# A change to a kernel

A Trainium2 kernel in raw Bass. Each change is traced through the code before it is run; then its result is given, and at the end why.

## The inputs

From the reference program:

~~~python
kernel_name = 'mk_lm_tower_d2_tok_ids1024_r4_1094bd'
~~~

The reference program's inputs, by name, type and shape:

~~~text
x: int32 [8, 256]
mask_BS_i1_0: int32 [8, 256]
L0_tok_emb: float32 [28, 256]
L0_tok_pca_lookup: float32 [28, 20]
L0_tok_proj_w: float32 [20, 256]
L0_tok_proj_b: float32 [256]
L0_tok_fus_w: float32 [512, 256]
L0_tok_fus_b: float32 [256]
L0_tok_ln_g: float32 [256]
L0_tok_ln_b: float32 [256]
L0_attn_wq: float32 [256, 256]
L0_attn_aq: float32 [16, 256]
L0_attn_bq: float32 [256, 16]
L0_attn_wk: float32 [256, 256]
L0_attn_ak: float32 [16, 256]
L0_attn_bk: float32 [256, 16]
L0_attn_wv: float32 [256, 256]
L0_attn_av: float32 [16, 256]
L0_attn_bv: float32 [256, 16]
L0_attn_wo: float32 [256, 256]
L0_attn_ao: float32 [16, 256]
L0_attn_bo: float32 [256, 16]
L0_ffn_w_gate: float32 [704, 256]
L0_ffn_w_up: float32 [704, 256]
L0_ffn_w_down: float32 [256, 704]
L1_attn_w_qkv: float32 [256, 3072]
L1_attn_b_qkv: float32 [3072]
L1_attn_w_out: float32 [1024, 256]
L1_attn_b_out: float32 [256]
L1_attn_ln_gamma: float32 [256]
L1_attn_ln_beta: float32 [256]
L1_ffn_Wqkv: float32 [6, 256, 3072]
L1_ffn_q_scale: float32 [6, 64]
L1_ffn_k_scale: float32 [6, 64]
L1_ffn_Wo: float32 [6, 1024, 256]
L1_ffn_ln_g: float32 [6, 256]
L1_ffn_ln_b: float32 [6, 256]
L1_ffn_W1: float32 [6, 256, 1364]
L1_ffn_b1: float32 [6, 1364]
L1_ffn_W2: float32 [6, 682, 256]
L1_ffn_b2: float32 [6, 256]
~~~

## The kernel

This version passes the check below. Parts that the changes do not touch are left out, as marked.

~~~python
from contextlib import ExitStack
import numpy as np
import concourse.bass as bass
from concourse import mybir
F32 = mybir.dt.float32
I32 = mybir.dt.int32
ALU = mybir.AluOpType
ACT = mybir.ActivationFunctionType
AX = mybir.AxisListType
P = 128
B, S, D = 8, 256, 256
KD = D // P
PAD = S + 1
SLOTS = B + 1
H, HD = 16, 64
INNER = H * HD
HG = 4
NG = H // HG
GW = HG * HD
QT = S // P
# ... lines 21 to 27 left out
BLK = 16
# ... lines 29 to 31 left out
def wait(eng, sem, value):
    if isinstance(value, int) and value <= 0:
        return
    eng.wait_ge(sem, value)
class Phase:
    def __init__(self, nc, name):
        self.nc, self.name, self.stack, self.sems = nc, name, ExitStack(), []
    def sb(self, name, shape, dt=F32):
        return self.stack.enter_context(self.nc.sbuf_tensor(f"{self.name}_{name}", shape, dt))
    def psum(self, name, shape, dt=F32):
        return self.stack.enter_context(self.nc.psum_tensor(f"{self.name}_{name}", shape, dt))
    def sem(self, name):
        s = self.stack.enter_context(self.nc.semaphore(f"{self.name}_{name}"))
        self.sems.append(s)
        return s
# ... lines 47 to 51 left out
def tokens(x, k, b, n=1, shift=False):
    v = x[:, k, :].rearrange("p (b t) -> p b t", t=PAD)
    at = 0 if shift and k == 1 else 1
    return v[:, bass.ds(b, n), at:at + S]
def layer_norm(nc, name, src, dst, ones, eps, shift=False, gamma=None, beta=None):
    ph = Phase(nc, name)
    sq = ph.sb("sq", [P, KD, B * S])
    std = ph.sb("std", [P, B * S])
    stats = ph.psum("stats", [P, B, 2, S])
    mean_ready, centred, squared = ph.sem("mean_ready"), ph.sem("centred"), ph.sem("squared")
    var_ready, std_ready, rstd_ready = ph.sem("var_ready"), ph.sem("std_ready"), ph.sem("rstd_ready")
    scaled = ph.sem("scaled")
    def psum_at(b, which):
        return stats[:, bass.ds(b, 1), which, :].rearrange("p a t -> p (a t)")
    with nc.Block() as block:
        @block.tensor
        def _(pe):
            with pe.Fori(0, B) as b:
                for k in range(KD):
                    mm = pe.matmul(psum_at(b, 0), ones[:, :], tokens(src, k, b, 1, shift).rearrange("p a t -> p (a t)"),
                                   start=(k == 0), stop=(k == KD - 1))
                mm.then_inc(mean_ready, 1)
            with pe.Fori(0, B) as b:
                pe.wait_ge(squared, b + 1)
                for k in range(KD):
                    mm = pe.matmul(psum_at(b, 1), ones[:, :], sq[:, k, bass.ds(b * S, S)],
                                   start=(k == 0), stop=(k == KD - 1))
                mm.then_inc(var_ready, 1)
        @block.scalar
        def _(act):
            with act.Fori(0, B) as b:
                act.wait_ge(centred, b + 1)
                for k in range(KD):
                    op = act.activation(sq[:, k, bass.ds(b * S, S)], tokens(dst, k, b).rearrange("p a t -> p (a t)"),
                                        ACT.Square)
                op.then_inc(squared, 1)
            with act.Fori(0, B) as b:
                act.wait_ge(var_ready, b + 1)
                act.activation(std[:, bass.ds(b * S, S)], psum_at(b, 1), ACT.Sqrt, bias=eps[:, :]).then_inc(std_ready, 1)
            if gamma is not None:
                with act.Fori(0, B) as b:
                    act.wait_ge(scaled, b + 1)
                    for k in range(KD):
                        view = tokens(dst, k, b).rearrange("p a t -> p (a t)")
                        act.activation(view, view, ACT.Identity, bias=beta[:, k:k + 1], scale=gamma[:, k:k + 1])
        @block.vector
        def _(dve):
            with dve.Fori(0, B) as b:
                dve.wait_ge(mean_ready, b + 1)
                for k in range(KD):
                    op = dve.tensor_tensor(tokens(dst, k, b).rearrange("p a t -> p (a t)"),
                                           tokens(src, k, b, 1, shift).rearrange("p a t -> p (a t)"),
                                           psum_at(b, 0), ALU.subtract)
                op.then_inc(centred, 1)
            with dve.Fori(0, B) as b:
                dve.wait_ge(std_ready, b + 1)
                s = std[:, bass.ds(b * S, S)]
                dve.reciprocal(s, s).then_inc(rstd_ready, 1)
                dve.wait_ge(rstd_ready, b + 1)
                for k in range(KD):
                    view = tokens(dst, k, b).rearrange("p a t -> p (a t)")
                    op = dve.tensor_tensor(view, view, s, ALU.mult)
                op.then_inc(scaled, 1)
    ph.close()
def attention(nc, name, kind, src, res, w_in, w_out, ident, mask, scale, keys, bias_in, bias_out,
              cos, sin, expo, loads):
# ... lines 118 to 124 stand in the diff
    q_t = ph.sb("q_t", [P, 2, 2, S])
    k_t = ph.sb("k_t", [P, 2, 2, S])
    v_sb = ph.sb("v_sb", [P, 2, QT, GW])
    probs = ph.sb("probs", [P, 4, QT, S])
# ... lines 129 to 144 stand in the diff
    score_full, score_free, max_ready = ph.sem("score_full"), ph.sem("score_free"), ph.sem("max_ready")
# ... lines 146 to 158 stand in the diff
        return [(kt, qt) for qt in range(QT) for kt in range(QT)
                if keys[qt][0] < (kt + 1) * P and keys[qt][1] > kt * P]
    with nc.Block() as block:
# ... lines 162 to 169 stand in the diff
                if part < 2:
                    for k in range(KD):
                        w = w_in[:, k, 0:2 * INNER].rearrange("p (s n) -> p s n", s=2)[:, :, g * GW:(g + 1) * GW]
                        mm = pe.matmul(bank, xs[:, k, part * P:(part + 1) * P], w, start=(k == 0), stop=(k == KD - 1))
                else:
                    for t in range(QT):
                        for k in range(KD):
                            mm = pe.matmul(bank[:, t * GW:(t + 1) * GW], xs[:, k, t * P:(t + 1) * P],
                                           w_in[:, k, 2 * INNER + g * GW:2 * INNER + (g + 1) * GW],
                                           start=(k == 0), stop=(k == KD - 1))
                mm.then_inc(proj_full, 1)
            def turn(src_tiles, fill):
                wait(pe, turn_free, fill)
# ... lines 183 to 194 stand in the diff
                    wait(pe, turn_free, k_fill(G) + 1)
                wait(pe, score_free, N - 1)
                r = slice((j % 2) * HD, (j % 2 + 1) * HD)
                for qt in range(QT):
                    a, z = keys[qt]
                    mm = pe.matmul(score_ps[:, j % 2, qt, a:z], q_t[r, g % 2, j // 2, qt * P:(qt + 1) * P],
                                   k_t[r, g % 2, j // 2, a:z], start=True, stop=True)
                mm.then_inc(score_full, 1)
            def turn_probs(N, j):
                wait(pe, exp_done, N + 1)
                wait(pe, pt_ready, N)
                for kt, qt in blocks():
                    mm = pe.transpose(probs_t_ps[:, kt, qt * P:(qt + 1) * P], probs[:, j, qt, kt * P:(kt + 1) * P], ident[:, :])
                mm.then_inc(pt_full, 1)
# ... lines 209 to 271 stand in the diff
            body(B, forward=False)
# ... lines 273 to 286 stand in the diff
                dst = (q_t, k_t)[which][:, g % 2, :, :]
                act.activation(dst, turn_ps[:, :, :], ACT.Copy).then_inc(turn_free, 1)
# ... lines 289 to 299 stand in the diff
                wait(act, val_done, N - 1)
                if len(blocks()) == QT * QT:
                    op = act.activation(probs_t[:, j % 2, :, :], probs_t_ps[:, :, :], ACT.Copy)
                else:
                    act.activation(probs_t[:, j % 2, 0, :], probs_t_ps[:, 0, :], ACT.Copy)
                    op = act.activation(probs_t[:, j % 2, 1, P:S], probs_t_ps[:, 1, P:S], ACT.Copy)
# ... lines 306 to 348 stand in the diff
            body(B, forward=False)
        @block.vector
        def _(dve):
            def maxima(N, j):
                wait(dve, score_full, N + 1)
                wait(dve, pt_full, N - 3)
                dve.sem_inc(dve_hold, 1)
                for qt in range(QT):
                    a, z = keys[qt]
                    op = dve.tensor_tensor_reduce(probs[:, j, qt, a:z], score_ps[:, j % 2, qt, a:z], mask[:, qt, a:z],
                                                  1.0, -3e38, ALU.add, ALU.max, row_max[:, j, qt:qt + 1])
                op.then_inc(score_free, 1)
# ... lines 361 to 382 stand in the diff
                    op = dve.tensor_tensor(view(qk_rot[:, t, :])[:, :, :, lo:lo + half], view(bank)[:, :, :, other:other + half],
# ... lines 384 to 467 stand in the diff
        @block.sync
        def _(sp):
            for n, (dst, source) in enumerate(loads):
                sp.dma_start(dst, source).then_inc(loaded, 16)
            wait(sp, loaded, 16 * len(loads))
    ph.close()
def feed_forward(nc, name, src, res, w1, b1, w2, b2, loads):
    ph = Phase(nc, name)
    CH = 2 * S
    gate = ph.sb("gate", [P, 2, CH])
    hid = ph.sb("hid", [P, FT, CH])
    up_ps = ph.psum("up_ps", [P, 2, 2, CH])
    down_ps = ph.psum("down_ps", [P, 2, KD, CH])
    up_full, gate_ready, hid_ready = ph.sem("up_full"), ph.sem("gate_ready"), ph.sem("hid_ready")
    down_full, res_done, loaded = ph.sem("down_full"), ph.sem("res_done"), ph.sem("loaded")
    width = [min(P, FF - m * P) for m in range(FT)]
    with nc.Block() as block:
        @block.tensor
        def _(pe):
            def up(c, m):
                wait(pe, hid_ready, FT * c + m - 1)
                for part in (0, 1):
                    for k in range(KD):
                        mm = pe.matmul(up_ps[0:width[m], m % 2, part, :].rearrange("p (b t) -> p b t", t=S),
                                       w1[:, k, part * FF + m * P:part * FF + m * P + width[m]],
                                       tokens(src, k, 2 * c, 2), start=(k == 0), stop=(k == KD - 1))
                mm.then_inc(up_full, 1)
            def down(c, parity, m):
                wait(pe, hid_ready, FT * c + m + 1)
                if m == 0:
                    wait(pe, res_done, c - 1)
                for n in range(KD):
                    mm = pe.matmul(down_ps[:, parity, n, :], w2[0:width[m], m, n * P:(n + 1) * P], hid[0:width[m], m, :],
                                   start=(m == 0), stop=(m == FT - 1))
                if m == FT - 1:
                    mm.then_inc(down_full, 1)
            def body(c, parity):
                for m in range(FT + 2):
                    if m < FT:
                        up(c, m)
                    if m >= 2:
                        down(c, parity, m - 2)
            body(0, 0)
            body(1, 1)
            with pe.Fori(1, B // 4) as c:
                body(2 * c, 0)
                body(2 * c + 1, 1)
        @block.scalar
        def _(act):
            def body(c):
                for m in range(FT):
                    wait(act, up_full, FT * c + m + 1)
                    wait(act, hid_ready, FT * c + m - 1)
# ... lines 521 to 526 left out
        def _(dve):
            def add(c, parity):
                wait(dve, down_full, c + 1)
                for n in range(KD):
                    r = tokens(res, n, 2 * c, 2)
                    op = dve.scalar_tensor_tensor(r, down_ps[:, parity, n, :].rearrange("p (b t) -> p b t", t=S),
                                                  b2[:, n:n + 1], r, ALU.add, ALU.add)
                op.then_inc(res_done, 1)
            def body(c, parity):
                for m in range(FT):
# ... lines 537 to 540 left out
                    dve.scalar_tensor_tensor(hid[0:w, m, :], up_ps[0:w, m % 2, 0, :], b1[0:w, m:m + 1],
                                             gate[0:w, m % 2, :], ALU.add, ALU.mult).then_inc(hid_ready, 1)
                add(c, parity)
# ... lines 544 to 549 left out
        def _(sp):
            for dst, source in loads:
                sp.dma_start(dst, source).then_inc(loaded, 16)
            wait(sp, loaded, 16 * len(loads))
    ph.close()
def token_features(nc, consts, dram, emb, pca, proj, proj_b, fus, fus_b, dst, loads):
    ph = Phase(nc, "tok")
    CH = 2 * S
# ... lines 558 to 565 left out
    look_ps = ph.psum("look_ps", [P, KD + 1, CH])
    proj_ps = ph.psum("proj_ps", [P, KD, CH])
    fus_ps = ph.psum("fus_ps", [P, KD, CH])
    got_ids, loaded, zeroed, step = ph.sem("got_ids"), ph.sem("loaded"), ph.sem("zeroed"), ph.sem("step")
    looked, kept, windowed, projected = ph.sem("looked"), ph.sem("kept"), ph.sem("windowed"), ph.sem("projected")
    biased, fused, stored, added = ph.sem("biased"), ph.sem("fused"), ph.sem("stored"), ph.sem("added")
    chunk = lambda x, c: x[:, bass.ds(c * CH, CH)]
    with nc.Block() as block:
        @block.sync
        def _(sp):
            sp.dma_start(ids[:, :], dram["x"].unsqueeze(0).broadcast_to([V, B * S])).then_inc(got_ids, 16)
            sp.dma_start(mask_i[:, :], dram["mask"].unsqueeze(0).broadcast_to([PCA, B * S])).then_inc(got_ids, 16)
            for d, source in loads:
                sp.dma_start(d, source).then_inc(loaded, 16)
            wait(sp, loaded, 16 * len(loads))
        @block.vector
        def _(dve):
# ... lines 583 to 589 left out
            dve.tensor_tensor(length[:, :, :], mask[:, :, 0:S], mask[:, :, 1:S + 1], ALU.add).then_inc(step, 1)
            dve.wait_ge(step, 3)
            dve.tensor_tensor(length[:, :, :], length[:, :, :], mask[:, :, 2:S + 2], ALU.add).then_inc(step, 1)
# ... lines 593 to 595 left out
            dve.reciprocal(length[:, :, :], length[:, :, :]).then_inc(step, 1)
            dve.wait_ge(step, 6)
            with dve.Fori(0, B // 2) as c:
                two = lambda x, lo=0: x[:, bass.ds(c * 2, 2), lo:lo + S]
                dve.wait_ge(looked, c + 1)
                dve.tensor_tensor(two(masked, 1), look_ps[0:PCA, KD, :].rearrange("p (b t) -> p b t", t=S), two(mask, 1),
                                  ALU.mult).then_inc(added, 1)
                dve.wait_ge(added, 4 * c + 1)
                dve.tensor_tensor(two(window), two(masked, 0), two(masked, 1), ALU.add).then_inc(added, 1)
                dve.wait_ge(added, 4 * c + 2)
                dve.tensor_tensor(two(window), two(window), two(masked, 2), ALU.add).then_inc(added, 1)
                dve.wait_ge(added, 4 * c + 3)
                dve.tensor_tensor(two(window), two(window), two(length), ALU.mult).then_inc(added, 1)
# ... lines 609 to 611 left out
                for m in range(KD):
                    op = dve.tensor_scalar(tokens(dst, m, c * 2, 2), fus_ps[:, m, :].rearrange("p (b t) -> p b t", t=S),
                                           fus_b[:, m:m + 1], None, ALU.add)
                op.then_inc(stored, 1)
        @block.scalar
        def _(act):
            with act.Fori(0, B // 2) as c:
# ... lines 619 to 621 left out
                for m in range(KD):
                    op = act.activation(comb[:, KD + m, :], proj_ps[:, m, :], ACT.Identity, bias=proj_b[:, m:m + 1])
                op.then_inc(biased, 1)
        @block.tensor
        def _(pe):
            def chunk_of(c):
# ... lines 628 to 632 left out
                for m in range(KD):
                    mm = pe.matmul(proj_ps[:, m, :], proj[:, m * P:(m + 1) * P],
                                   window[:, bass.ds(c * 2, 2), :].rearrange("p b t -> p (b t)"), start=True, stop=True)
                mm.then_inc(projected, 1)
                pe.wait_ge(biased, c + 1)
                wait(pe, stored, c)
                for m in range(KD):
                    for k in range(2 * KD):
                        mm = pe.matmul(fus_ps[:, m, :], fus[:, k, m * P:(m + 1) * P], comb[:, k, :],
                                       start=(k == 0), stop=(k == 2 * KD - 1))
                mm.then_inc(fused, 1)
# ... lines 644 to 648 left out
def merge_lora(nc, w_in, w_out, a_in, b_in, a_out, b_out):
    ph = Phase(nc, "lora")
    RANK = 16
    ps = ph.psum("ps", [P, 8, 512])
    full, done = ph.sem("full"), ph.sem("done")
# ... lines 654 to 656 left out
    pieces += [(w_out[:, k, :], a_out[:, k * P:(k + 1) * P], b_out[:, :]) for k in range(INNER // P)]
    with nc.Block() as block:
        @block.tensor
        def _(pe):
            for n, (w, a, b) in enumerate(pieces):
                wait(pe, done, n - 7)
                pe.matmul(ps[:, n % 8, 0:w.shape[1]], a, b, start=True, stop=True).then_inc(full, 1)
        @block.vector
        def _(dve):
            for n, (w, a, b) in enumerate(pieces):
                dve.wait_ge(full, n + 1)
                dve.scalar_tensor_tensor(w, ps[:, n % 8, 0:w.shape[1]], 1.0 / RANK, w, ALU.mult, ALU.add).then_inc(done, 1)
    ph.close()
class Quantiser:
    STEPS = 14
    def __init__(self, ph, rows, n):
        self.step = ph.sem("quant_step")
# ... lines 674 to 676 left out
        self.scale = ph.sb("scale", [P, rows * n // BLK])
        self.inverse = ph.sb("inverse", [P, rows * n // BLK])
    def __call__(self, dve, out, mag, sign, level, before):
        n = mag.shape[1]
        sc, inv = self.scale[:, 0:n // BLK], self.inverse[:, 0:n // BLK]
        blocks = lambda x: x.rearrange("p (b e) -> p b e", e=BLK)
        spread = lambda x: x.unsqueeze(2).broadcast_to([P, n // BLK, BLK])
# ... lines 684 to 690 left out
        then(dve.tensor_scalar(sc, sc, 1.0 / 6.0, 1e-12, ALU.mult, ALU.max))
        then(dve.reciprocal(inv, sc))
        then(dve.tensor_tensor(blocks(mag), blocks(mag), spread(inv), ALU.mult))
        then(dve.tensor_scalar(level, mag, 5.0, 2.0, ALU.is_gt, ALU.mult))
        then(dve.scalar_tensor_tensor(level, mag, 3.5, level, ALU.is_gt, ALU.add))
        then(dve.scalar_tensor_tensor(level, mag, 2.5, level, ALU.is_gt, ALU.add))
        then(dve.tensor_scalar(level, level, 2.0, None, ALU.mult))
        for threshold in (1.75, 1.25, 0.75, 0.25):
            then(dve.scalar_tensor_tensor(level, mag, threshold, level, ALU.is_gt, ALU.add))
        then(dve.scalar_tensor_tensor(level, level, 0.5, sign, ALU.mult, ALU.mult))
        then(dve.tensor_tensor(blocks(out), blocks(level), spread(sc), ALU.mult))
        assert made == self.STEPS
def quantise_weights(nc, gate_t, up_t, down_t, dram, ident, loads):
    ph = Phase(nc, "qw")
    raw = ph.sb("raw", [P, 3, 6 * D])
    q = Quantiser(ph, 1, 6 * D)
    turn_ps = ph.psum("turn_ps", [P, 2, 512])
    got, abs_ready, sign_ready, ready = ph.sem("got"), ph.sem("abs_ready"), ph.sem("sign_ready"), ph.sem("ready")
    turned, kept, loaded, zeroed = ph.sem("turned"), ph.sem("kept"), ph.sem("loaded"), ph.sem("zeroed")
# ... lines 710 to 712 left out
    def turns(i):
        if i < 2:
            dst = (gate_t, up_t)[i]
            for t in range(QFT):
                w = P if t < full else rest
                for k in range(KD):
                    yield dst[:, k, t * P:t * P + w], raw[0:w, i, t * D + k * P:t * D + (k + 1) * P], w
# ... lines 720 to 724 left out
    with nc.Block() as block:
        @block.sync
        def _(sp):
# ... lines 728 to 734 left out
            for d, source in loads:
                sp.dma_start(d, source).then_inc(loaded, 16)
            wait(sp, loaded, 16 * len(loads))
# ... lines 738 to 746 left out
        def _(dve):
            dve.memset(raw[:, 0:2, full * D:QFT * D], 0.0).then_inc(zeroed, 1)
            for i in range(3):
# ... lines 750 to 755 left out
                for n_, (dst, tile, w) in enumerate(turns(i)):
                    dve.wait_ge(turned, f + n_ + 1)
                    dve.tensor_copy(dst, turn_ps[0:dst.shape[0], (f + n_) % 2, 0:dst.shape[1]]).then_inc(kept, 1)
        @block.tensor
        def _(pe):
            f = 0
            for i in range(3):
                pe.wait_ge(ready, i + 1)
                for dst, tile, w in turns(i):
# ... lines 765 to 769 left out
def quantised_feed_forward(nc, src, res, gate_t, up_t, down_t, ident, loads):
    ph = Phase(nc, "qff")
    HF = QF // 2
# ... lines 773 to 785 left out
    staged, x_turned, x_abs, x_sign, x_quant = (ph.sem(n) for n in ("staged", "x_turned", "x_abs", "x_sign", "x_quant"))
    xq_turned, xq_kept, gu_ready, silu_ready = (ph.sem(n) for n in ("xq_turned", "xq_kept", "gu_ready", "silu_ready"))
    h_ready, h_abs, h_sign, h_quant, hq_turned = (ph.sem(n) for n in ("h_ready", "h_abs", "h_sign", "h_quant", "hq_turned"))
    x_hold = ph.sem("x_hold")
    hq_kept, y_ready, added, loaded = (ph.sem(n) for n in ("hq_kept", "y_ready", "added", "loaded"))
    widths = [min(P, QF - t * P) for t in range(QFT)]
    PER = 2 * Quantiser.STEPS
    with nc.Block() as block:
        @block.sync
        def _(sp):
            for d, source in loads:
                sp.dma_start(d, source).then_inc(loaded, 16)
            wait(sp, loaded, 16 * len(loads))
        @block.gpsimd
        def _(pool):
            def stage(b):
                wait(pool, x_turned, 2 * b)
                for t in range(2):
                    for k in range(KD):
                        op = pool.tensor_copy(xs[:, t, k, :], tokens(src, k, b)[:, :, t * P:(t + 1) * P].rearrange("p a t -> p (a t)"))
                op.then_inc(staged, 1)
# ... lines 807 to 810 left out
        def _(pe):
            def turn_x(n, t, b):
                wait(pe, staged, b + 1)
                wait(pe, xq_kept, n)
                for k in range(KD):
                    mm = pe.transpose(x_ps[:, k * P:(k + 1) * P], xs[:, t, k, :], ident[:, :])
                mm.then_inc(x_turned, 1)
            def turn_xq(n):
                wait(pe, x_quant, n + 1)
                for k in range(KD):
                    mm = pe.transpose(x_ps[:, D + k * P:D + (k + 1) * P], xq[:, k * P:(k + 1) * P], ident[:, :])
                mm.then_inc(xq_turned, 1)
            def gate_up(n):
                wait(pe, xq_kept, n + 1)
                wait(pe, h_ready, n)
                for i, w in enumerate((gate_t, up_t)):
                    for half in range(2):
                        for k in range(KD):
                            mm = pe.matmul(gu_ps[:, 2 * i + half, 0:HF], xq_t[:, k, :], w[:, k, half * HF:(half + 1) * HF],
                                           start=(k == 0), stop=(k == KD - 1))
                mm.then_inc(gu_ready, 1)
            def down(n):
                wait(pe, h_quant, n + 1)
                wait(pe, hq_kept, n)
                for t in range(QFT):
                    w = widths[t]
                    mm = pe.transpose(h_ps[0:w, t // 4, (t % 4) * P:(t % 4 + 1) * P], hq[:, t * P:t * P + w], ident[:, :])
                mm.then_inc(hq_turned, 1)
                wait(pe, hq_kept, n + 1)
                wait(pe, added, n)
                for m in range(KD):
                    for t in range(QFT):
                        w = widths[t]
                        mm = pe.matmul(y_ps[:, m, :], down_t[0:w, t, m * P:(m + 1) * P], hq_t[0:w, t, :],
                                       start=(t == 0), stop=(t == QFT - 1))
                mm.then_inc(y_ready, 1)
# ... lines 847 to 898 left out
        def _(dve):
# ... lines 900 to 919 left out
            def add(n, t, b):
# ... lines 921 to 939 left out
def program(nc, dram, out):
    whole = ExitStack()
    def sb(name, shape, dt=F32):
        return whole.enter_context(nc.sbuf_tensor(name, shape, dt))
# ... lines 944 to 947 left out
    w_out = sb("w_out", [P, INNER // P, D])
# ... lines 949 to 961 left out
    loaded, pca_zeroed = start.sem("loaded"), start.sem("pca_zeroed")
# ... lines 963 to 967 left out
    with nc.Block() as block:
        @block.sync
        def _(sp):
            sp.wait_ge(pca_zeroed, 1)
            for dst, source in first:
                sp.dma_start(dst, source).then_inc(loaded, 16)
            sp.wait_ge(loaded, 16 * len(first))
# ... lines 975 to 992 left out
    bias_in, bias_out = bias.sb("in", [P, 3 * INNER]), bias.sb("out", [P, KD])
# ... lines 994 to 1020 left out
    cos, sin = sb("cos", [P, QT, 2, HD]), sb("sin", [P, QT, 2, HD])
# ... lines 1022 to 1041 left out
        for dst, name in ((b1, "b1"), (b2, "b2"), (ln_g, "ln_g"), (ln_b, "ln_b")):
# ... lines 1043 to 1045 left out
    pre_loaded = pre.sem("loaded")
    pre_loads = [(cos_base[:, :, :, :], dram["cos"]), (sin_base[:, :, :, :], dram["sin"]), (mask[:, :, :], dram["local"])]
    pre_loads += attention_loads(0)
    with nc.Block() as block:
        @block.sync
        def _(sp):
            for dst, source in pre_loads:
                sp.dma_start(dst, source).then_inc(pre_loaded, 16)
# ... lines 1054 to 1067 left out
    summed, stored = end.sem("summed"), end.sem("stored")
    with nc.Block() as block:
        @block.vector
        def _(dve):
            for k in range(KD):
                dve.tensor_tensor(tokens(xn, k, 0, B), tokens(h, k, 0, B), tokens(xr, k, 0, B), ALU.add).then_inc(summed, 1)
        @block.sync
        def _(sp):
            for k in range(KD):
                sp.wait_ge(summed, k + 1)
                sp.dma_start(out[k * P:(k + 1) * P, :].rearrange("p (b t) -> p b t", t=S), tokens(xn, k, 0, B)).then_inc(stored, 16)
# ... lines 1079 to 1081 left out
def constants():
# ... lines 1083 to 1092 left out
    scale = (base[None, :] ** power[:, None]).astype(np.float32)
    scale = np.concatenate([scale, scale], -1)
    sign = np.where(np.arange(HD) < HD // 2, -1.0, 1.0)
    cos = np.stack([np.cos(freqs) * scale, np.cos(freqs) / scale], 1)
# ... lines 1097 to 1101 left out
        "cos": tiled(cos), "sin": tiled(sin),
# ... lines 1103 to 1146 left out
~~~

## The check

Each version is built for the chip and then run in the instruction-level simulator with its race detector on. The run must end, and the outputs must be finite and agree with the reference within bounds. A version can fail by a data race, a semaphore race, a deadlock, NaN or inf, wrong values, a read of memory that it has not written, or a refusal by the build. The simulator fills memory that was never written with NaN and refuses most reads of bytes that still belong to an earlier tile.

## Change 1, to the kernel above

~~~diff
--- before.py
+++ after.py
@@ -118,7 +118,7 @@
     ph = Phase(nc, name)
     rope = kind == "rope"
     xs = ph.sb("xs", [P, KD, S])
-    qk = ph.sb("qk", [P, QT, 2 * GW])
+    qk = ph.sb("qk", [P, 2, QT, 2 * GW])
     qk_rot = ph.sb("qk_rot", [P, QT, 2 * GW]) if rope else None
     sq = ph.sb("sq", [P, QT, 2 * GW]) if rope else None
     ssq = ph.sb("ssq", [P, QT, 2 * HG]) if rope else None
@@ -129,16 +129,15 @@
     probs_t = ph.sb("probs_t", [P, 2, QT, S])
     row_max = ph.sb("row_max", [P, 4, QT])
     neg_max = ph.sb("neg_max", [P, 4, QT])
-    row_sum = ph.sb("row_sum", [P, 2, QT * HG])
-    inv_sum = ph.sb("inv_sum", [P, QT * HG])
+    row_sum = ph.sb("row_sum", [P, 2, 2, QT * 2])
+    inv_sum = ph.sb("inv_sum", [P, 2, QT * 2])
     out = ph.sb("out", [P, QT, GW])
     out_t = ph.sb("out_t", [P, 2, S])
     proj_ps = ph.psum("proj_ps", [P, 2, 512])
     score_ps = ph.psum("score_ps", [P, 2, QT, S])
     probs_t_ps = ph.psum("probs_t_ps", [P, QT, S])
     turn_ps = ph.psum("turn_ps", [P, 2, S])
-    val_ps = ph.psum("val_ps", [P, QT, HG, HD])
-    out_ps = ph.psum("out_ps", [P, KD, S])
+    val_ps = ph.psum("val_ps", [P, 2, 512])
     xs_ready, proj_full, proj_free = ph.sem("xs_ready"), ph.sem("proj_full"), ph.sem("proj_free")
     sq_done, ssq_done, qk_ready, pool_step = ph.sem("sq_done"), ph.sem("ssq_done"), ph.sem("qk_ready"), ph.sem("pool_step")
     turn_full, turn_free = ph.sem("turn_full"), ph.sem("turn_free")
@@ -146,13 +145,25 @@
     exp_done, pt_full, pt_ready = ph.sem("exp_done"), ph.sem("pt_full"), ph.sem("pt_ready")
     val_done, inv_ready, out_ready = ph.sem("val_done"), ph.sem("inv_ready"), ph.sem("out_ready")
     dve_hold, pool_hold = ph.sem("dve_hold"), ph.sem("pool_hold")
-    wo_done, res_done, loaded, cleared = ph.sem("wo_done"), ph.sem("res_done"), ph.sem("loaded"), ph.sem("cleared")
+    loaded, cleared = ph.sem("loaded"), ph.sem("cleared")
     def q_fill(G):
         return 0 if isinstance(G, int) and G == 0 else 3 * G - 1
     def k_fill(G):
         return 1 if isinstance(G, int) and G == 0 else 3 * G
     def out_fill(G):
         return 3 * G + 4
+    def v_fill(G):
+        return 3 * G + 2 if isinstance(G, int) and G < 3 else 4 * G - 1
+    def qk_fill(G, t):
+        return 3 * G + t if isinstance(G, int) and G < 4 else 4 * G - 3 + t
+    def w_fill(G):
+        if isinstance(G, int) and G >= NG * B - 2:
+            return 4 * NG * B + 3 + G - (NG * B - 2)
+        return 4 * G + 12
+    def proj_bank(fill, steady):
+        return proj_ps[:, fill % 2 if isinstance(fill, int) else steady, :]
+    def pair_of(ps, pair):
+        return ps[:, pair, 0:QT * 2 * HD].rearrange("p (t h d) -> p t h d", t=QT, d=HD)
     def back(N, forward):
         return not isinstance(N, int) or (N >= 0 and (forward or N < HG * NG * B))
     def blocks():
@@ -162,8 +173,8 @@
         @block.tensor
         def _(pe):
             def project(G, g, part, batch):
-                f = 3 * G + part
-                bank = proj_ps[:, (3 * g + part) % 2, :]
+                f = v_fill(G) if part == 2 else qk_fill(G, part)
+                bank = proj_bank(f, (1, 0, 1)[part])
                 wait(pe, proj_free, f - 1)
                 if g == 0 and part == 0:
                     wait(pe, xs_ready, batch + 1)
@@ -183,12 +194,12 @@
                 for i, j, tile in src_tiles:
                     mm = pe.transpose(turn_ps[:, i, j * P:(j + 1) * P], tile, ident[:, :])
                 mm.then_inc(turn_full, 1)
-            def turn_qk(G, which):
+            def turn_qk(G, g, which):
                 if rope:
                     wait(pe, qk_ready, 2 * G + 2)
                 else:
-                    wait(pe, proj_free, 3 * G + 2)
-                turn([(i, t, qk[:, t, which * GW + i * P:which * GW + (i + 1) * P]) for i in range(2) for t in range(QT)],
+                    wait(pe, proj_free, qk_fill(G, 1) + 1)
+                turn([(i, t, qk[:, g % 2, t, which * GW + i * P:which * GW + (i + 1) * P]) for i in range(2) for t in range(QT)],
                      (q_fill, k_fill)[which](G))
             def scores(N, G, g, j):
                 if j == 0:
@@ -209,63 +220,64 @@
             def values(N, G, g, j):
                 wait(pe, pt_ready, N + 1)
                 if j == 0:
-                    wait(pe, proj_free, 3 * G + 3)
-                    wait(pe, out_ready, G)
+                    wait(pe, proj_free, v_fill(G) + 1)
+                if j % 2 == 0:
+                    wait(pe, out_ready, 2 * G + j // 2 - 1)
                 for qt in range(QT):
                     kts = [kt for kt, q in blocks() if q == qt]
                     for kt in kts:
-                        mm = pe.matmul(val_ps[:, qt, j, :], probs_t[:, j % 2, kt, qt * P:(qt + 1) * P],
+                        mm = pe.matmul(pair_of(val_ps, j // 2)[:, qt, j % 2, :], probs_t[:, j % 2, kt, qt * P:(qt + 1) * P],
                                        v_sb[:, g % 2, kt, j * HD:(j + 1) * HD], start=(kt == kts[0]), stop=(kt == kts[-1]))
                 mm.then_inc(val_done, 1)
             def turn_out(G):
-                wait(pe, out_ready, G + 1)
+                wait(pe, out_ready, 2 * G + 2)
                 turn([(i, t, out[:, t, i * P:(i + 1) * P]) for i in range(2) for t in range(QT)], out_fill(G))
-            def project_out(G, b, g):
+            def project_out(G, g):
+                f = w_fill(G)
                 wait(pe, turn_free, out_fill(G) + 1)
-                if g == 0:
-                    wait(pe, res_done, b)
-                for k in range(2):
-                    for m in range(KD):
-                        mm = pe.matmul(out_ps[:, m, :], w_out[:, 2 * g + k, m * P:(m + 1) * P], out_t[:, k, :],
-                                       start=(g == 0 and k == 0 and m == 0), stop=(g == NG - 1 and k == 1),
-                                       skip_group_check=True)
-                mm.then_inc(wo_done, 1)
+                wait(pe, proj_free, f - 1)
+                for m in range(KD):
+                    for k in range(2):
+                        mm = pe.matmul(proj_bank(f, 0)[:, m * S:(m + 1) * S], w_out[:, 2 * g + k, m * P:(m + 1) * P],
+                                       out_t[:, k, :], start=(k == 0), stop=(k == 1))
+                mm.then_inc(proj_full, 1)
             def body(b, forward=True):
                 for g in range(NG):
                     G = NG * b + g
-                    gn, gp = (g + 1) % NG, (g - 1) % NG
+                    gn, gp, gq = (g + 1) % NG, (g - 1) % NG, (g + 2) % NG
                     for j in range(HG):
                         N = HG * G + j
-                        if forward and j == 3:
-                            turn_qk(G + 1, 0)
-                        elif forward:
+                        if forward and j < 3:
                             scores(N + 1, G, g, j + 1)
                         if back(N - 1, forward):
                             turn_probs(N - 1, (j - 1) % HG)
-                        if j == 3 and back(HG * (G - 1), forward):
-                            project_out(G - 1, b if g else b - 1, gp)
+                        if j == 0 and forward:
+                            project(G + 1, gn, 2, b + (g + 1) // NG)
+                        if j == 1 and back(HG * (G - 2), forward):
+                            project_out(G - 2, gq)
+                        if j == 2:
+                            if back(HG * (G - 1), forward):
+                                turn_out(G - 1)
+                            if forward:
+                                project(G + 2, gq, 0, b + (g + 2) // NG)
                         if j == 3 and forward:
-                            turn_qk(G + 1, 1)
+                            turn_qk(G + 1, gn, 0)
+                            project(G + 2, gq, 1, b + (g + 2) // NG)
+                            turn_qk(G + 1, gn, 1)
                         if back(N - 2, forward):
                             values(N - 2, G if j >= 2 else G - 1, g if j >= 2 else gp, (j - 2) % HG)
-                        if j == 2 and back(HG * (G - 1), forward):
-                            turn_out(G - 1)
                         if j == 3 and forward:
                             scores(N + 1, G + 1, gn, 0)
-                        if forward and j == 0:
-                            project(G + 1, gn, 2, b + (gn == 0))
-                        if forward and j == 3:
-                            project(G + 2, (g + 2) % NG, 0, b + (g + 2) // NG)
-                            project(G + 2, (g + 2) % NG, 1, b + (g + 2) // NG)
                     if not forward:
+                        project_out(G - 1, gp)
                         break
             for part in range(3):
                 project(0, 0, part, 0)
-            turn_qk(0, 0)
-            turn_qk(0, 1)
-            scores(0, 0, 0, 0)
             project(1, 1, 0, 0)
             project(1, 1, 1, 0)
+            turn_qk(0, 0, 0)
+            turn_qk(0, 0, 1)
+            scores(0, 0, 0, 0)
             body(0)
             with pe.Fori(1, B) as b:
                 body(b)
@@ -273,14 +285,15 @@
         @block.scalar
         def _(act):
             def stage(b):
-                wait(act, proj_full, 3 * NG * b)
+                wait(act, proj_full, 4 * NG * b - 4)
                 for k in range(KD):
                     op = act.activation(xs[:, k, :], tokens(src, k, b, 1, rope).rearrange("p a t -> p (a t)"), ACT.Copy)
                 op.then_inc(xs_ready, 1)
             def square(G, g, t):
-                wait(act, proj_full, 3 * G + t + 1)
+                f = qk_fill(G, t)
+                wait(act, proj_full, f + 1)
                 wait(act, ssq_done, 2 * (G - 1) + t + 1)
-                act.activation(sq[:, t, :], proj_ps[:, (3 * g + t) % 2, :], ACT.Square).then_inc(sq_done, 1)
+                act.activation(sq[:, t, :], proj_bank(f, 1 - t), ACT.Square).then_inc(sq_done, 1)
             def keep_qk(G, g, which):
                 wait(act, turn_full, (q_fill, k_fill)[which](G) + 1)
                 wait(act, score_full, HG * (G - 1))
@@ -289,11 +302,11 @@
             def exps(N, G, g, j):
                 wait(act, max_ready, N + 1)
                 if j == 0:
-                    wait(act, out_ready, G - 1)
+                    wait(act, out_ready, 2 * G - 2)
                 for qt in range(QT):
                     a, z = keys[qt]
                     op = act.activation(probs[:, j, qt, a:z], probs[:, j, qt, a:z], ACT.Exp, bias=neg_max[:, j, qt:qt + 1],
-                                        scale=scale, accum_out=row_sum[:, g % 2, qt * HG + j:qt * HG + j + 1])
+                                        scale=scale, accum_out=row_sum[:, g % 2, j // 2, 2 * qt + j % 2:2 * qt + j % 2 + 1])
                 op.then_inc(exp_done, 1)
             def keep_probs_t(N, j):
                 wait(act, pt_full, N + 1)
@@ -306,43 +319,42 @@
                 op.then_inc(pt_ready, 1)
             def keep_out_t(G):
                 wait(act, turn_full, out_fill(G) + 1)
-                wait(act, wo_done, G)
+                if not (isinstance(G, int) and G == 0):
+                    wait(act, proj_full, w_fill(G - 1) + 1)
                 act.activation(out_t[:, :, :], turn_ps[:, :, :], ACT.Copy).then_inc(turn_free, 1)
             def body(b, forward=True):
                 for g in range(NG):
                     G = NG * b + g
-                    gn = (g + 1) % NG
+                    gn, gq = (g + 1) % NG, (g + 2) % NG
                     for j in range(HG):
                         N = HG * G + j
-                        if forward and j == 3:
-                            keep_qk(G + 1, gn, 0)
+                        if forward and j == 1 and g == NG - 2:
+                            stage(b + 1)
                         if back(N - 1, forward):
                             keep_probs_t(N - 1, (j - 1) % HG)
-                        if forward and j == 3:
-                            keep_qk(G + 1, gn, 1)
                         if j == 2 and back(HG * (G - 1), forward):
-                            if forward:
+                            keep_out_t(G - 1)
+                        if forward:
+                            if j < 3:
                                 exps(N + 1, G, g, j + 1)
-                            keep_out_t(G - 1)
-                        elif forward:
-                            exps(N + 1, G if j < 3 else G + 1, g if j < 3 else gn, (j + 1) % HG)
-                        if forward and j == 1 and g == NG - 2:
-                            stage(b + 1)
-                        if forward and rope and j == 3:
-                            square(G + 2, (g + 2) % NG, 0)
-                            square(G + 2, (g + 2) % NG, 1)
+                            if rope and j == 2:
+                                square(G + 2, gq, 0)
+                            if j == 3:
+                                keep_qk(G + 1, gn, 0)
+                                if rope:
+                                    square(G + 2, gq, 1)
+                                keep_qk(G + 1, gn, 1)
+                                exps(N + 1, G + 1, gn, 0)
                     if not forward:
                         break
             stage(0)
             if rope:
-                square(0, 0, 0)
-                square(0, 0, 1)
+                for G in (0, 1):
+                    square(G, G, 0)
+                    square(G, G, 1)
             keep_qk(0, 0, 0)
             keep_qk(0, 0, 1)
             exps(0, 0, 0, 0)
-            if rope:
-                square(1, 1, 0)
-                square(1, 1, 1)
             body(0)
             with act.Fori(1, B) as b:
                 body(b)
@@ -361,22 +373,24 @@
                 wait(dve, score_free, N + 1)
                 dve.tensor_scalar(neg_max[:, j, :], row_max[:, j, :], -scale, None, ALU.mult).then_inc(max_ready, 1)
             def turn_heads(G, g, t):
-                bank = proj_ps[:, (3 * g + t) % 2, :]
+                f = qk_fill(G, t)
+                bank = proj_bank(f, 1 - t)
                 if not rope:
-                    wait(dve, proj_full, 3 * G + t + 1)
-                    wait(dve, turn_full, k_fill(G - 1) + 1)
+                    wait(dve, proj_full, f + 1)
+                    if not (isinstance(G, int) and G < 2):
+                        wait(dve, turn_full, k_fill(G - 2) + 1)
                     w = bias_in[:, 0:2 * INNER].rearrange("p (s n) -> p s n", s=2)[:, :, g * GW:(g + 1) * GW]
-                    dve.tensor_tensor(qk[:, t, :].rearrange("p (s n) -> p s n", s=2), bank.rearrange("p (s n) -> p s n", s=2),
+                    dve.tensor_tensor(qk[:, g % 2, t, :].rearrange("p (s n) -> p s n", s=2), bank.rearrange("p (s n) -> p s n", s=2),
                                       w, ALU.add).then_inc(proj_free, 1)
                     return
                 wait(dve, sq_done, 2 * G + t + 1)
                 wait(dve, qk_ready, 2 * (G - 1) + t + 1)
                 dve.tensor_reduce(ssq[:, t, :], sq[:, t, :].rearrange("p (h d) -> p h d", d=HD), AX.X, ALU.add).then_inc(ssq_done, 1)
-                if not (isinstance(G, int) and G == 0):
-                    wait(dve, turn_full, k_fill(G - 1) + 1)
+                if not (isinstance(G, int) and G < 2):
+                    wait(dve, turn_full, k_fill(G - 2) + 1)
                 view = lambda x: x.rearrange("p (s h d) -> p s h d", s=2, h=HG)
                 table = lambda x, lo, hi: x[:, t, :, lo:hi].unsqueeze(2).broadcast_to([P, 2, HG, hi - lo])
-                dve.tensor_tensor(view(qk[:, t, :]), view(bank), table(cos, 0, HD), ALU.mult)
+                dve.tensor_tensor(view(qk[:, g % 2, t, :]), view(bank), table(cos, 0, HD), ALU.mult)
                 half = HD // 2
                 for lo in (0, half):
                     other = half - lo
@@ -384,84 +398,94 @@
                                            table(sin, lo, lo + half), ALU.mult)
                 op.then_inc(proj_free, 1)
             def keep_v(G, g):
-                wait(dve, proj_full, 3 * G + 3)
+                wait(dve, proj_full, v_fill(G) + 1)
                 wait(dve, val_done, HG * (G - 1))
                 dst = v_sb[:, g % 2, :, :]
-                bank = proj_ps[:, (3 * g + 2) % 2, :].rearrange("p (t n) -> p t n", t=QT)
+                bank = proj_bank(v_fill(G), 1).rearrange("p (t n) -> p t n", t=QT)
                 if rope:
                     op = dve.tensor_copy(dst, bank)
                 else:
                     w = bias_in[:, 2 * INNER + g * GW:2 * INNER + (g + 1) * GW].unsqueeze(1).broadcast_to([P, QT, GW])
                     op = dve.tensor_tensor(dst, bank, w, ALU.add)
                 op.then_inc(proj_free, 1)
-            def norm(G, g):
-                wait(dve, val_done, HG * G + HG)
-                dve.reciprocal(inv_sum[:, :], row_sum[:, g % 2, :]).then_inc(inv_ready, 1)
-                wait(dve, turn_full, out_fill(G - 1) + 1 if not isinstance(G, int) or G else 0)
-                dve.wait_ge(inv_ready, G + 1)
-                dve.tensor_tensor(out[:, :, :].rearrange("p t (h d) -> p (t h) d", d=HD),
-                                  val_ps[:, :, :, :].rearrange("p t h d -> p (t h) d"),
-                                  inv_sum[:, :].unsqueeze(2).broadcast_to([P, QT * HG, HD]), ALU.mult).then_inc(out_ready, 1)
-            def residual(b):
-                wait(dve, wo_done, NG * b + NG)
+            def norm(G, g, pair):
+                wait(dve, val_done, HG * G + 2 * pair + 2)
+                dve.reciprocal(inv_sum[:, pair, :], row_sum[:, g % 2, pair, :]).then_inc(inv_ready, 1)
+                if not (isinstance(G, int) and G == 0):
+                    wait(dve, turn_full, out_fill(G - 1) + 1)
+                dve.wait_ge(inv_ready, 2 * G + pair + 1)
+                dst = out[:, :, pair * P:(pair + 1) * P].rearrange("p t (h d) -> p t h d", d=HD)
+                inv = inv_sum[:, pair, :].rearrange("p (t h) -> p t h", h=2).unsqueeze(3).broadcast_to([P, QT, 2, HD])
+                dve.tensor_tensor(dst, pair_of(val_ps, pair), inv, ALU.mult).then_inc(out_ready, 1)
+            def residual(G, g, b):
+                f = w_fill(G)
+                wait(dve, proj_full, f + 1)
                 for m in range(KD):
-                    r = tokens(res, m, b).rearrange("p a t -> p (a t)")
-                    op = dve.scalar_tensor_tensor(r, out_ps[:, m, :], bias_out[:, m:m + 1], r, ALU.add, ALU.add)
-                op.then_inc(res_done, 1)
+                    r, y = tokens(res, m, b).rearrange("p a t -> p (a t)"), proj_bank(f, 0)[:, m * S:(m + 1) * S]
+                    if g == 0:
+                        op = dve.scalar_tensor_tensor(r, y, bias_out[:, m:m + 1], r, ALU.add, ALU.add)
+                    else:
+                        op = dve.tensor_tensor(r, y, r, ALU.add)
+                op.then_inc(proj_free, 1)
             def body(b, forward=True):
                 for g in range(NG):
                     G = NG * b + g
-                    gn, gp = (g + 1) % NG, (g - 1) % NG
+                    gn, gp, gq = (g + 1) % NG, (g - 1) % NG, (g + 2) % NG
                     for j in range(HG):
                         N = HG * G + j
-                        if j == 3 and g == 0 and back(HG * (G - 1), forward):
-                            residual(b - 1)
+                        if j == 3 and forward:
+                            turn_heads(G + 2, gq, 1)
+                            norm(G, g, 0)
                         if forward:
                             maxima(N + 1, (j + 1) % HG)
-                            if j == 3:
-                                turn_heads(G + 2, (g + 2) % NG, 0)
-                                turn_heads(G + 2, (g + 2) % NG, 1)
-                        if forward and j == 0:
-                            keep_v(G + 1, gn)
-                        if j == 1 and back(HG * (G - 1), forward):
-                            norm(G - 1, gp)
+                        if j == 1:
+                            if back(HG * (G - 1), forward):
+                                norm(G - 1, gp, 1)
+                            if forward:
+                                keep_v(G + 1, gn)
+                            if back(HG * (G - 2), forward):
+                                residual(G - 2, gq, b + (g - 2) // NG)
+                        if j == 2 and forward:
+                            turn_heads(G + 2, gq, 0)
                     if not forward:
+                        residual(G - 1, gp, b - 1)
                         break
             op = dve.memset(probs[:, :, :, :], 0.0)
             op.then_inc(cleared, 1)
             turn_heads(0, 0, 0)
             turn_heads(0, 0, 1)
             keep_v(0, 0)
+            turn_heads(1, 1, 0)
+            turn_heads(1, 1, 1)
             wait(dve, cleared, 1)
             maxima(0, 0)
-            turn_heads(1, 1, 0)
-            turn_heads(1, 1, 1)
             body(0)
             with dve.Fori(1, B) as b:
                 body(b)
             body(B, forward=False)
         @block.gpsimd
         def _(pool):
-            def scale_heads(G, t):
+            def scale_heads(G, g, t):
                 step = 3 * (2 * G + t)
                 wait(pool, ssq_done, 2 * G + t + 1)
                 pool.sem_inc(pool_hold, 1)
                 pool.tensor_scalar(ssq[:, t, :], ssq[:, t, :], 1e-24, None, ALU.max).then_inc(pool_step, 1)
                 pool.wait_ge(pool_step, step + 1)
                 pool.tensor_tensor(ssq[:, t, :], ssq[:, t, :], expo[:, :], ALU.pow).then_inc(pool_step, 1)
-                wait(pool, proj_free, 3 * G + t + 1)
-                pool.tensor_tensor(qk[:, t, :], qk[:, t, :], qk_rot[:, t, :], ALU.add).then_inc(pool_step, 1)
+                wait(pool, proj_free, qk_fill(G, t) + 1)
+                pool.tensor_tensor(qk[:, g % 2, t, :], qk[:, g % 2, t, :], qk_rot[:, t, :], ALU.add).then_inc(pool_step, 1)
                 pool.wait_ge(pool_step, step + 3)
-                view = qk[:, t, :].rearrange("p (h d) -> p h d", d=HD)
+                view = qk[:, g % 2, t, :].rearrange("p (h d) -> p h d", d=HD)
                 pool.tensor_tensor(view, view, ssq[:, t, :].unsqueeze(2).broadcast_to([P, 2 * HG, HD]), ALU.mult)\
                     .then_inc(qk_ready, 1)
             def body(b):
                 for g in range(NG):
-                    scale_heads(NG * b + g + 1, 0)
-                    scale_heads(NG * b + g + 1, 1)
+                    scale_heads(NG * b + g + 2, (g + 2) % NG, 0)
+                    scale_heads(NG * b + g + 2, (g + 2) % NG, 1)
             if rope:
-                scale_heads(0, 0)
-                scale_heads(0, 1)
+                for G in (0, 1):
+                    scale_heads(G, G, 0)
+                    scale_heads(G, G, 1)
                 body(0)
                 with pool.Fori(1, B) as b:
                     body(b)
~~~

### Trace

1. The hunks in order.
- Buffers: `qk` gains a parity index. `row_sum` and `inv_sum` split by pair. `val_ps` becomes two 512-wide banks. `out_ps`, `wo_done` and `res_done` go.
- Fill helpers: `v_fill`, `qk_fill`, `w_fill`, `proj_bank` and `pair_of` are added.
- PE: `project`, `turn_qk`, `values`, `turn_out` and `project_out` get new counts. The output projection now goes through `proj_ps`, and the body is reordered.
- ACT: `stage`, `square`, `exps` and `keep_out_t` get new counts, and the body is reordered.
- DVE: `turn_heads`, `keep_v` and `norm` (per pair) change. `residual` now runs once per group, and the body is reordered.
- Pool: `scale_heads` runs two groups ahead.

2. PSUM size. `proj_ps` takes 2 banks, `score_ps` 2×2×256×4 = 4096 B or 2 banks, `probs_t_ps` 1, `turn_ps` 1 and `val_ps` 2. The sum is 8 of 8, so it fits. `qk` adds 2×512×4 = 4 KiB per partition of SBUF; the full total cannot be formed from the printed lines.

3. Do the fill formulas match PE order?
- The prologue issues 0, 1, 2 (G=0), then `project(1,…)` as 3, 4.
- G=0 issues v(1)=5 and qk(2)=6, 7. G=1 issues v(2)=8 and qk(3)=9, 10.
- G=2 issues v(3)=4·3−1=11, w(0)=12 and qk(4)=13, 14. G=3 issues 15, 16, 17, 18.
- A steady trip issues v(G+1)=4G+3, w(G−2)=4G+4, qk(G+2)=4G+5 and 4G+6. The banks are 1, 0, 1, 0, which match the steady arguments 1, 0, (1, 0).
- G=31 issues 127, 128, 129, 130. The tail gives w(30)=4·32+3=131 in bank 1 and w(31)=132 in bank 0.

All agree.

4. Does DVE free fills in that order? The prologue frees 0..4. In the body, j=1 does `keep_v(G+1)` then `residual(G-2…)`, j=2 does `turn_heads(…,0)` and j=3 does `turn_heads(…,1)`, which is 4G+3..4G+6. The tail frees 131, then 132. The order is the same, so each `wait(pe, proj_free, f - 1)` covers fill f−2, the last user of that bank.

5. Prologue deadlock? `project(1,1,1,0)` is f=4 and needs `proj_free` 3, which `keep_v(0,0)` supplies; that waits only for `proj_full` 3. `turn_heads(1,1,0)` needs `qk_ready` 1 from Pool, which needs no PE turn. The `turn_full` wait is skipped for G<2 because each parity of `qk` is fresh. No cycle appears.

6. Steady deadlock? DVE at j=3 runs `norm(G, g, 0)`, waiting for `val_done` 4G+2, which is `values(4G+1)`. PE issues that after `project(G + 2, gq, 1, …)`, f=4G+6, which needs `proj_free` 4G+5. `residual(G-2)` gave that at j=1.

DVE's preceding `turn_heads(G+2,1)` needs ACT's `square(G + 2, gq, 1)`. That follows `keep_qk(G+1,0)`, whose turn PE issues before the projection. At j=1, `norm(G-1, gp, 1)` needs `values(4G-1)`, which PE issues at j=1 before it needs anything from that `norm`. `turn_out(G-1)` follows at j=2. The chain goes forward.

7. Staging. `stage(b)` waits for `4 * NG * b - 4`; the last read of `xs` for batch b−1 is v(4b−1), fill 16b−5, so the count 16b−4 covers it. It is called in the trip where PE projects that v at j=0. `project(4b,0)` waits for `xs_ready` at j=2. Closed.

8. Pair handling. `values` waits for `2 * G + j // 2 - 1`: pair 0 needs `norm(G-1,0)`, count 2G−1, and pair 1 needs count 2G. While DVE reads one pair's bank, PE writes the other's. `start` on a later column range clears only the bits, as the Trainium skill's PSUM page says; earlier groups there are complete, so their data stays. `row_sum[g%2]` is rewritten after `out_ready` 2G−2, meaning both norms of G−2. `inv_sum` is read after `inv_ready` 2G+pair+1. All order correctly.

9. Turns and `out_t`. `turn_full` runs 0, 1, 2, 3, out(0)=4, 5, 6, out(1)=7, as `out_fill(G) = 3G+4` says. `keep_out_t(G-1)` overwrites `out_t` after `proj_full` w(G−2)+1, its last reader. In the tail, `keep_out_t(31)` waits for 132, which w(30) supplies. Pool's `qk_fill` waits agree with step 3.

10. `residual` now reads and writes the same `r = tokens(res, m, b)` four times per batch on DVE. What orders one read-modify-write after the previous? The VectorE page states that program order on DVE does not make a same-engine read after write safe without a semaphore. The kernel elsewhere waits for such pairs, for instance `wait(dve, cleared, 1)` and `dve.wait_ge(added, 4 * c + 1)`.

For the steady trip, residual of fill f increments `proj_free` to f+1. PE's fill f+2 waits for f+1, and fill f+4 follows on PE. The next residual waits for `proj_full` f+5. The order is carried through PE.

11. The same question in the tail. residual(29) is fill 128, count 129. `project_out(30)`, f=131, waits for `proj_free` 130, so 30 is ordered after 29.

residual(30) is fill 131 and raises `proj_free` to 132. `project_out(31)`, f=132, waits only for `proj_free` 131, which `turn_heads(33,1)` of fill 130 already supplies. So `wait(dve, proj_full, 133)` in residual(31) does not include residual(30).

12. Does another path order them? `project_out(31)` also waits for `turn_free` from `keep_out_t(31)`. That depends on `turn_out(31)`, on `out_ready` 64 from `norm(31,1)`, which DVE issues before residual(30), and on `proj_full` 132, which is PE's own. None follows residual(30)'s completion. In `body(B, forward=False)`, DVE has nothing after `residual(G - 2, gq, …)` except `residual(G - 1, gp, b - 1)`; j=2 and j=3 add no wait. Both address batch 7: `b + (0 - 2) // 4` = 7 and `b - 1` = 7.

So residual(31) reads and overwrites `res` bytes whose write by residual(30) no semaphore orders. The m=1 instruction between the two m=0 accesses is not a wait.

13. Forecast: no deadlock, bank or flag fault was found in the traced places. The unordered pair at the tail exists on every schedule, since the semaphore graph lacks the edge. Actual values would probably still be right, because DVE issues the two in order. The race detector is expected to report the `res` read-modify-write of group 31 against that of group 30.

Verdict before the run: it fails with a data race (chance of passing: 10 in 100).

### Result

The version failed with a data race.

~~~text
RaceCondition: Single-core race (core 0)
READ(h) without proper synchronization with prior op WRITE(h) which is DVE instruction #1076, but this READ is only synchronized with DVE instructions through #1075.
Prior Instruction I-2919 : DVE TensorTensor wait:S[attn0_proj_full]>=132 out=[dt.float32@h_set+1800:[[4626, 128], [1, 256]]] in=[dt.float32@attn0_proj_ps_set+512:[[1024, 128], [1, 256]], dt.float32@h_set+1800:[[4626, 128], [1, 256]]] op=AluOpType.add 
Current Instruction I-2922 : DVE TensorTensor wait:S[attn0_proj_full]>=133 out=[dt.float32@h_set+1800:[[4626, 128], [1, 256]]] in=[dt.float32@attn0_proj_ps_set:[[1024, 128], [1, 256]], dt.float32@h_set+1800:[[4626, 128], [1, 256]]] op=AluOpType.add 
~~~

## Trying a fix

Steps 11 and 12 found it. The prior write I-2919, which waits for `attn0_proj_full` 132, is residual(30), m=0; I-2922, which waits for 133, is residual(31) at the same `h` offset 1800=7×257+1. DVE needs `proj_free` 132, which residual(30) supplies.

~~~diff
--- before.py
+++ after.py
@@ -449,4 +449,5 @@
                             turn_heads(G + 2, gq, 0)
                     if not forward:
+                        wait(dve, proj_free, w_fill(G - 1))
                         residual(G - 1, gp, b - 1)
                         break
~~~

In the tail `w_fill(31)` is 132, reached only when residual(30) of fill 131 has completed. DVE issues that increment before the new wait, and PE projects fill 131 without needing the second residual, so no deadlock is added. Steady trips keep their order through PE. No buffer or count changes. A later attention phase of the other kind could still show a fault that this stop hid. Chance of passing: 88 in 100.

The patched version passed the check.

The pass confirms that the tail lacked one completion edge; the patched version was not run on a chip. The wait cures the fault by having DVE await its own earlier update, without holding PE back. It gives up only the unordered start of the last `residual`. The forecast's possible later fault did not appear.

## Why change 1 failed

The deciding rule comes from the message: a read must be synchronised with the earlier write, and DVE issue order does not count. Before the change `residual` ran once per batch, on different bytes each time.

For a chip, the VectorE page measured stale same-engine reads between consecutive ops, and lists one intervening DVE op as removing them. The m=1 op of the earlier update lies between the named pair, so probably only the checker objects; not run.

The trace in hindsight. The forecast was right; steps 11 and 12 decided it.

Step 13 gives a false reason, "because DVE issues the two in order": the VectorE page says issue order does not make such a read safe; what it lists as removing the hazard, and what is present here, is one intervening DVE op. Step 10's "safe without a semaphore" omits that same remedy.

Step 10's example `wait(dve, cleared, 1)` separates two writes to `probs`, that of the `memset` and that of `maxima(0, 0)`; it is not a read after a write.

To carry over. When an update becomes a repeated read-modify-write ordered only through another engine's bank-reuse waits, recompute that chain where the fill spacing shrinks, such as the tail: with two banks, fill f waits for the release of fill f−2, not for that of fill f−1.
